# A change to a kernel

A Trainium2 kernel in raw Bass. Each change is traced through the code before it is run; then its result is given, and at the end why.

## The inputs

From the reference program:

~~~python
kernel_name = 'mk_prb_d1_jaxref_r8_b76f73'
~~~

The reference program's inputs, by name, type and shape:

~~~text
L0_attn_u: float32 [4, 512, 128]
L0_attn_W_in: float32 [128, 812]
L0_attn_W_out: float32 [256, 128]
L0_attn_dt_bias: float32 [4]
L0_attn_B_bias: float32 [4, 128]
L0_attn_C_bias: float32 [4, 128]
L0_attn_B_norm_w: float32 [128]
L0_attn_C_norm_w: float32 [128]
L0_attn_D: float32 [4]
L0_ffn_Wr: float32 [128, 16]
L0_ffn_br: float32 [16]
L0_ffn_W1: float32 [16, 128, 512]
L0_ffn_W3: float32 [16, 128, 512]
L0_ffn_W2: float32 [16, 512, 128]
L0_ffn_gamma: float32 [16, 128]
L0_ffn_beta: float32 [16, 128]
~~~

## The kernel

This version passes the check below. Parts that the changes do not touch are left out, as marked.

~~~python
import concourse.bass as bass
from concourse import mybir
from contextlib import ExitStack
def build(nc, A_u, A_Win, A_Wout, A_dtb, A_Bb, A_Cb, A_Bw, A_Cw, A_D, A_Wr, A_br, A_W1, A_W3, A_W2,
          A_gamma, A_beta, A_out):
    fp32, bf16, fp16, i32 = mybir.dt.float32, mybir.dt.bfloat16, mybir.dt.float16, mybir.dt.int32
    ALU = mybir.AluOpType
    ACT = mybir.ActivationFunctionType
    X = mybir.AxisListType.X
    P = 128
    NBATCH, SEQ, DM = A_u.shape
    NT = NBATCH * SEQ // P
    TB = SEQ // P
    T = NT * P
    NH, DS = A_Bb.shape
    DI = A_Wout.shape[0]
    HD = DI // NH
    NA = (A_Win.shape[1] - 2 * DI - 2 * DS - 3 * NH)
    NE, _, F = A_W1.shape
    FC = F // P
    TOPK = 2
    NQ = TOPK * NT
    ZX, BC = 2 * DI, 2 * DS
    NARROW = 3 * NH + NA + NE
    WIDE = ZX + BC
    H = P // 2
    HALVES = (TOPK * T - NE) // H + NE
    NFULL = TOPK * T // P
    NMIX = NE // 2
    assert HALVES - 2 * NFULL <= 2 * NMIX
    NB = NFULL + NMIX
    NU = NFULL + 2 * NMIX
    DUMP = 1 + TOPK * T
    NRES = DUMP + NB * P
    SETS = 4
    HALF = 3
    SLOTS = 2 * HALF
    FIVE, MIXED = 5, 2
    assert T <= 2048 and NA == 32
    assert NB == FIVE * NMIX and 2 * NB == FIVE * NT
    PRE = 8480
# ... lines 42 to 50 stand in the diff
    A_FLOOR = 1e-4
    SUMMED = 8
    ROWS = ((8, 10), (10, 12), (12, 14), (14, 16))
    MAGIC = 1.5 * 2.0 ** 23
    INV_2PI = 0.15915494309189535
    TWO_PI = 6.2831845
    HALF_PI = 1.5707963267948966
    TINY = 1e-37
    NEG = -1e30
    xn_dram = nc.dram_tensor("xn_dram", [T, DM], fp32, kind="Internal").ap()
    l_dram = nc.dram_tensor("l_dram", [NT, NH * P], fp32, kind="Internal").ap()
    e_dram = nc.dram_tensor("e_dram", [NT, NH * P], fp32, kind="Internal").ap()
    res_dram = nc.dram_tensor("res_dram", [NRES, DM], fp32, kind="Internal").ap()
    ctx = ExitStack()
    with ctx:
        def sb(name, shape, dt=fp32):
            return ctx.enter_context(nc.sbuf_tensor(name, shape, dt))
        def sem(name):
            return ctx.enter_context(nc.semaphore(name))
        def sems(name, n):
            return [sem(f"{name}{j}") for j in range(n)]
        bank = [ctx.enter_context(nc.psum_tensor(f"bank{i}", [P, 512], fp32)) for i in range(8)]
        w_up = sb("w_up", [P, SETS, 2, F])
        w2 = sb("w2", [P, SETS, FC, DM])
        gam = sb("gam", [P, SLOTS, DM])
        shift_y = sb("shift_y", [P, SLOTS, DM])
# ... lines 77 to 134 left out
        neg_h = flat_sd[:, 2 * P:4 * P].bitcast(bf16).rearrange("p (h i) -> p h i", i=P)
# ... lines 136 to 158 left out
        ones_h = scratch([P, P], bf16)
# ... lines 160 to 176 left out
        lg, rt, sc1, posb, pick = (scratch([P, NT, NE]) for _ in range(5))
# ... lines 178 to 209 left out
        at_full, at_mix, full_n, mix_n, behind = (scratch([P, 1]) for _ in range(5))
        cmp_f, cmp_m = (scratch([P, NE]) for _ in range(2))
# ... lines 212 to 225 left out
        x_in = sems("x_in", NBATCH)
        win_in, small_in, rest_in, xn_out, l_out = (sem(n) for n in (
            "win_in", "small_in", "rest_in", "xn_out", "l_out"))
# ... lines 229 to 236 left out
        adt_ready, L_psum, L_exp, L_copied, lrow_ready, erow_ready, bet_ready, betn_psum, omb_ready, turns_ready, theta_psum, theta_ready = (
            sem(n) for n in ("adt_ready", "L_psum", "L_exp", "L_copied", "lrow_ready", "erow_ready", "bet_ready", "betn_psum", "omb_ready",
                             "turns_ready", "theta_psum", "theta_ready"))
# ... lines 240 to 242 left out
        pos_used, gidx_ready, sidx_ready, blk_e_ready = (sem(n) for n in (
            "pos_used", "gidx_ready", "sidx_ready", "blk_e_ready"))
# ... lines 245 to 257 left out
        blk_in, gam_in, res_out = sems("f_blk_in", SLOTS), sems("f_gam_in", SLOTS), sems("f_res_out", SLOTS)
# ... lines 259 to 293 left out
        def blocks_of(t):
            b0 = FIVE * (t // 2) + 2 * (t % 2)
            return list(range(b0, b0 + 2 + t % 2))
# ... lines 297 to 299 left out
        def wait_xn(eng, t):
            b = t // TB
            if b in BY_ACT:
                eng.wait_ge(xnA_ready, BY_ACT.index(b) * TB + t % TB + 1)
# ... lines 304 to 306 left out
        def _(sp_):
            x_v = A_u.rearrange("b (j p) d -> p (b j) d", p=P)
            for b in range(NBATCH):
                sp_.dma_start(acc[:, b * TB:(b + 1) * TB, :], x_v[:, b * TB:(b + 1) * TB, :])\
                    .then_inc(x_in[b], 16)
            sp_.dma_start(w_in[:, WIDE:WIDE + NARROW - NE], A_Win[:, WIDE:]).then_inc(win_in, 16)
            sp_.dma_start(w_in[:, WIDE + NARROW - NE:], A_Wr).then_inc(win_in, 16)
            def spread(dst, src, done):
                sp_.dma_start(dst, src.rearrange("(o n) -> o n", o=1).to_broadcast([P, src.shape[0]]))\
# ... lines 316 to 318 left out
            sp_.dma_start(w_in[:, 0:WIDE], A_Win[:, 0:WIDE]).then_inc(rest_in, 16)
            spread(dskip[:, :], A_D, rest_in)
            spread(bias_kq[:, 0, :, :].rearrange("p h n -> p (h n)"), A_Bb.rearrange("h n -> (h n)"), rest_in)
            spread(bias_kq[:, 1, :, :].rearrange("p h n -> p (h n)"), A_Cb.rearrange("h n -> (h n)"), rest_in)
            spread(nw_kq[:, 0, :], A_Bw, rest_in)
            spread(nw_kq[:, 1, :], A_Cw, rest_in)
            sp_.dma_start(w_out[:, :, :], A_Wout.rearrange("(c p) d -> p c d", p=P)).then_inc(rest_in, 16)
            xn_v = xn_dram.rearrange("(t p) d -> p t d", p=P)
            for b in range(NBATCH):
                wait_xn(sp_, (b + 1) * TB - 1)
                sp_.dma_start(xn_v[:, b * TB:(b + 1) * TB, :], xrow[:, b * TB:(b + 1) * TB, :]).then_inc(xn_out, 16)
            def load(u):
                b, slot, old = user(u), u % SETS, u - SETS
                part = u - sets(b)[0]
                e = sp_.value_load(blk_e[0:1, expert(u):expert(u) + 1], min_val=0, max_val=NE - 1)
                if old >= 0:
                    sp_.wait_ge(f["h3_psum"], user(old) + 1)
                for n, w in enumerate((A_W1, A_W3)):
                    sp_.dma_start(w_up[:, slot, n, :], w[bass.ds(e, 1)].rearrange("o d f -> d (o f)"))\
                        .then_inc(up_in[slot], 16)
                again(sp_, f["res_ready"], b - SLOTS + 1)
                lo, hi = (part * H, (part + 1) * H) if mixed(b) else (0, P)
                for v, w in ((gam, A_gamma), (shift_y, A_beta)):
                    sp_.dma_start(v[lo:hi, b % SLOTS, :], w[bass.ds(e, 1), :].to_broadcast([hi - lo, DM]))\
                        .then_inc(gam_in[b % SLOTS], 16)
                if old >= 0:
                    sp_.wait_ge(f["y_psum"], user(old) + 1)
                sp_.dma_start(w2[:, slot, :, :], A_W2[bass.ds(e, 1)].rearrange("o (c p) d -> p (o c) d", p=P))\
                    .then_inc(w2_in[slot], 16)
            sp_.wait_ge(lrow_ready, 1)
            sp_.dma_start(l_dram.rearrange("t (h i) -> (t h) i", i=P), lrow[0:NT * NH, :]).then_inc(l_out, 16)
            sp_.wait_ge(erow_ready, 1)
            sp_.dma_start(e_dram.rearrange("t (h i) -> (t h) i", i=P), erow[0:NT * NH, :]).then_inc(e_out, 16)
            sp_.wait_ge(l_out, 16)
            for q, (t0, t1) in enumerate(ROWS):
                sp_.dma_start(decay[:, t0:t1, :], l_dram[t0:t1, :].unsqueeze(0).to_broadcast([P, t1 - t0, NH * P]))\
                    .then_inc(l_in[q], 16)
            def load_row(t):
                again(sp_, s["qs_ready"], t - 1)
                sp_.dma_start(e_row[:, t % 2, :], e_dram[t:t + 1, :].to_broadcast([P, NH * P])).then_inc(e_in[t % 2], 16)
            sp_.wait_ge(e_out, 16)
            load_row(0)
            load_row(1)
            sp_.wait_ge(blk_e_ready, 1)
            for t in range(NT):
# ... lines 364 to 369 stand in the diff
                if q == 0:
                    for b in range(NB - SLOTS, NB):
                        sp_.wait_ge(res_out[b % SLOTS], 16 * nth(b, SLOTS))
                    sp_.wait_ge(s["sd_ready"], TOPK * T // (NH * P))
                p0, p1 = PARTS[q], PARTS[q + 1]
                for k in range(TOPK):
                    rv = res_dram[1 + k * T:1 + (k + 1) * T, :].rearrange("(t p) d -> p t d", p=P)
                    dst = decay[:, :, :].rearrange("p t c -> p (t c)")[:, k * T:(k + 1) * T]\
                        .rearrange("p (t d) -> p t d", d=DM)
                    sp_.dma_start(dst[:, p0:p1, :], rv[:, p0:p1, :]).then_inc(res_in[q], 16)
            out_v = A_out.rearrange("b (j p) d -> p (b j) d", p=P)
            for q in range(4):
                sp_.wait_ge(fin_ready, q + 1)
                sp_.dma_start(out_v[:, PARTS[q]:PARTS[q + 1], :], acc[:, PARTS[q]:PARTS[q + 1], :])\
                    .then_inc(out_done, 16)
            sp_.wait_ge(out_done, 64)
        @block.gpsimd
        def _(pool):
            g = nc.gpsimd
            n = [0]
            def link(ins):
                n[0] += 1
                ins.then_inc(pool_step, 1)
                pool.wait_ge(pool_step, n[0])
            for m, v in ((ident, 0.0), (ones, 1.0), (tri, 1.0), (low, 1.0), (shift, 0.0), (wrap, 0.0),
                         (mhalf, -0.5), (ident_h, 0.0), (ones_h, 1.0), (tri_h, 1.0), (half_pi, HALF_PI)):
                last = g.memset(m[:, :], v)
            g.memset(neg_h[:, :, :], 0.0)
            link(g.iota(iota_e[:, :], [[1, NE]], base=0, channel_multiplier=0, allow_small_or_imprecise_dtypes=True))
            for m, cmp, fill, b0, cm, step in (
# ... lines 400 to 403 left out
                g.affine_select(out=m[:, :], in_=m[:, :], compare_op=cmp, fill=fill, base=b0,
                                pattern=[[step, P]], channel_multiplier=cm).then_inc(consts_set, 1)
            g.affine_select(out=neg_h[:, :, :], in_=neg_h[:, :, :], compare_op=ALU.is_gt, fill=NEG, base=0,
                            pattern=[[0, NH], [1, P]], channel_multiplier=-1).then_inc(consts_set, 1)
            for b in range(NBATCH):
# ... lines 409 to 459 left out
            for z in (wstate[:, :, :], eL[:, 2]):
                for b in range(NBATCH):
# ... lines 462 to 468 left out
            def cut_rows(t):
                q = [t0 <= t < t1 for t0, t1 in ROWS].index(True)
# ... lines 471 to 478 left out
            def gather(b):
# ... lines 480 to 482 left out
                g.indirect_dma_start(out=blk[:, b % SLOTS, :], out_offset=None, in_=xn_dram,
                                     in_offset=bass.IndirectOffsetOnAxis(ap=gidx[:, entry(b):entry(b) + 1], axis=0))\
                    .then_inc(blk_in[b % SLOTS], 16)
# ... lines 486 to 488 left out
            pool.wait_ge(xn_out, 16 * NBATCH)
# ... lines 490 to 511 left out
            pool.wait_ge(sidx_ready, 1)
# ... lines 513 to 530 left out
            def iteration(t, first, second, blocks):
                b0, b1, b2 = blocks
                if b0 is not None:
                    finish(b0 - 2)
                if first and t > 0:
                    rms_pow(t)
                if b0 is not None:
                    gather(b0 + SLOTS)
                if first and t > 0:
                    rot_sine(t)
                if b0 is not None:
                    store(b0 - 2)
                if t + 1 < NT:
                    square_own(t + 1)
                if b1 is not None:
                    finish(b1 - 2)
                    gather(b1 + SLOTS)
                    store(b1 - 2)
                if b2 is not None:
# ... lines 550 to 552 left out
                if first:
# ... lines 554 to 556 left out
        def _(pe):
            m = nc.tensor.matmul
            pe.wait_ge(consts_set, 8)
            for _ in range(WARM):
                m(bank[7][:, :], ones_h[:, :], neg_h[:, :, :].rearrange("p h i -> p (h i)"), start=True, stop=True)
            per = NT // 2
            for b in range(NBATCH + 1):
                if b < NBATCH:
                    for j in range(TB):
# ... lines 566 to 569 left out
                        if b < 2:
                            m(bank[7][:, 0:256], ones_h[:, :], neg_h[:, 0:2, :].rearrange("p h i -> p (h i)"),
# ... lines 572 to 579 left out
            pe.wait_ge(rest_in, 16 * RESTS)
            for q in range(2 * NBATCH):
# ... lines 582 to 587 left out
            for _ in range(WARM_ROUTING):
                m(bank[1][:, :], ones_h[:, :], neg_h[:, :, :].rearrange("p h i -> p (h i)"), start=True, stop=True)
            pe.wait_ge(both_ready, 1)
            for t in range(NT):
                last = m(bank[1][:, 0:NE], ones_h[:, :], both_h[:, t, :], start=(t == 0), stop=(t == NT - 1))
# ... lines 593 to 595 left out
            W = NT * NH
            b4 = bet.rearrange("p (b j) h -> p b j h", j=TB)
            o4 = bank[3][:, 0:W].rearrange("p (b j h) -> p b j h", j=TB, h=NH)
            m(bank[3][:, 0:W], shift[:, :], bet.rearrange("p t h -> p (t h)"), start=True, stop=False)
            m(o4[:, :, 0:TB - 1, :], wrap[:, :], b4[:, :, 1:TB, :], start=False, stop=True).then_inc(betn_psum, 1)
            pe.wait_ge(adt_ready, 1)
            a_v = adt.rearrange("p t h -> p (t h)")
            m(bank[2][:, 0:W], tri, a_v, start=True, stop=True)
            m(bank[2][:, W:2 * W], low, a_v, start=True, stop=True)
            m(bank[2][:, 2 * W:3 * W], ones, a_v, start=True, stop=True)
            m(bank[2][0:W, 3 * W:3 * W + P], a_v, tri, start=True, stop=True).then_inc(L_psum, 1)
            m(bank[0][:, 0:NT * NE], tri_h[:, :], both_h.rearrange("p t e -> p (t e)"),
              start=True, stop=False)
            for d in range(1, NT):
                last = m(bank[0][:, d * NE:NT * NE], ones_h[:, :],
                  both_h[:, 0:NT - d, :].rearrange("p t e -> p (t e)"), start=False, stop=(d == NT - 1))
            last.then_inc(pos_psum, 1)
            pe.wait_ge(z_ready, 2 * NBATCH)
            def sum_decays(t):
                out = bank[ARMS[t % 3]]
                again(pe, decay_ready, t - 2)
                for h in range(NH):
                    m(out[:, h * P:(h + 1) * P], adt[:, t, h:h + 1].to_broadcast([P, P]), tri,
                      start=(h == 0), stop=False)
                m(out[:, :], ident_h[:, :], neg_h[:, :, :].rearrange("p h i -> p (h i)"),
                  start=False, stop=True).then_inc(arm_psum, 1)
# ... lines 622 to 627 stand in the diff
                m(bank[THETA[b]][:, :], tri, v, start=True, stop=False)
                for d in range(1, TB):
                    last = m(bank[THETA[b]][:, d * P:], ones, v[:, 0:(TB - d) * P], start=False, stop=(d == TB - 1))
                last.then_inc(theta_psum, 1)
            def invert(k):
                pe.wait_ge(hot_ready, k + 1)
                for t in range(NT):
                    q = k * NT + t
                    last = m(bank[6][:, 0:NB], lane_h[k][:, t, :], row_h[:, q, :], start=(q == 0), stop=(q == NQ - 1))
                if k == TOPK - 1:
                    last.then_inc(perm_psum, 1)
            def project_x(t):
                again(pe, s["x_ready"], t)
                again(pe, s["xs_ready"], t)
                again(pe, s["xd_ready"], t)
                m(bank[0][:, 0:DI], xnT[:, t * P:(t + 1) * P], w_in[:, DI:2 * DI], start=True, stop=True)\
                    .then_inc(s["x_psum"], 1)
            def project_bc(t):
                again(pe, s["state_ready"], t - 1)
                m(bank[1][:, 0:BC], xnT[:, t * P:(t + 1) * P], w_in[:, ZX:WIDE], start=True, stop=True)\
                    .then_inc(s["bc_psum"], 1)
            for t in range(SUMMED):
                sum_decays(t)
            sum_turns(0)
            pe.wait_ge(pos_used, 1)
            project_x(0)
            project_bc(0)
            invert(0)
            pe.wait_ge(expert_ready, 1)
            pe.wait_ge(omb_ready, 1)
            nc.tensor.transpose(bank[3][0:1, 0:NU], full_n[0:NU], ident[0:NU, 0:NU]).then_inc(expert_psum, 1)
            sum_turns(1)
            sum_turns(2)
            invert(1)
            sum_turns(3)
# ... lines 663 to 670 stand in the diff
                last.then_inc(s["kT_psum"], 1)
                again(pe, s["y_ready"], t)
                for h in range(NH):
                    last = nc.tensor.transpose(bank[3][:, h * P:(h + 1) * P], kq[:, 1, h, :], ident[:, :])
                last.then_inc(s["qT_psum"], 1)
            def state_product(t):
                pe.wait_ge(s["xs_ready"], t + 1)
                again(pe, s["state_ready"], t)
                for h in range(NH):
                    last = m(bank[1][:, DI + h * HD:DI + (h + 1) * HD], kq[:, 0, h, :], xs_w[:, h, :],
                             start=True, stop=True)
                last.then_inc(s["state_psum"], 1)
            def scores(u):
                pe.wait_ge(s["kT_ready"], u + 1)
                pe.wait_ge(s["qT_ready"], u + 1)
                for h in range(NH):
                    last = m(bank[2][:, h * P:(h + 1) * P], kqT[:, 0, h * P:(h + 1) * P],
                             kqT[:, 1, h * P:(h + 1) * P], start=True, stop=True)
                last.then_inc(s["score_psum"], 1)
            def inter(u):
                again(pe, s["acc_done"], u)
                pe.wait_ge(s["xd_ready"], u + 1)
                for c in range(2):
                    m(bank[3][:, c * P:(c + 1) * P], x_d[:, u % 2, 2 * c:2 * c + 2, :].rearrange("p h d -> p (h d)"),
                      ident[:, :], is_transpose=True, start=(c == 0), stop=False)
                again(pe, s["state_ready"], u)
                pe.wait_ge(s["qs_ready"], u + 1)
                for h in range(NH):
                    lo, c = h % 2 * HD, h // 2 * P
                    last = m(bank[3][lo:lo + HD, c:c + P], state[:, h, :], qs[:, h * P:(h + 1) * P],
                             start=False, stop=False)
                last.then_inc(s["inter_psum"], 1)
# ... lines 703 to 717 left out
            def turn_block(b):
                if exists(b):
                    pe.wait_ge(blk_in[b % SLOTS], 16 * nth(b, SLOTS))
                    again(pe, f["blkT_ready"], b)
                    again(pe, f["turned"], mixes(b - 2))
                    nc.tensor.transpose(bank[6][:, 0:P], blk[:, b % SLOTS, :], ident[:, :])\
                        .then_inc(f["blkT_psum"], 1)
# ... lines 725 to 732 left out
                    u = sets(b)[0]
                    for c in range(FC):
                        last = m(bank[out][:, c * P:(c + 1) * P], w_up[:, u % SETS, n, c * P:(c + 1) * P],
                                 blkT[:, b % 2, :], start=True, stop=True)
                last.then_inc(f[done], 1)
            def rise(b):
                if exists(b):
                    pe.wait_ge(f["blkT_ready"], b + 1)
                    for u in sets(b):
                        pe.wait_ge(up_in[u % SETS], 32 * nth(u, SETS))
                    again(pe, f["gl_ready"], b)
                    up(b, 0, 4, "h1_psum")
                    again(pe, f["hm_ready"], b)
                    up(b, 1, 5, "h3_psum")
            def turn_h(b):
                if mixed(b):
                    pe.wait_ge(f["hm_ready"], b + 1)
                    pe.wait_ge(f["blkT_ready"], min(b + 3, NB))
                    for c in range(FC):
                        last = nc.tensor.transpose(bank[6][:, c * P:(c + 1) * P], hm[:, b % 2, c * P:(c + 1) * P],
                                                   ident[:, :])
                    last.then_inc(f["turned_psum"], 1)
            def down(b):
                if not exists(b):
                    return
                pe.wait_ge(f["hm_ready"], b + 1)
# ... lines 759 to 766 stand in the diff
                    if mixed(b):
                        for k, u in enumerate(sets(b)):
                            last = m(bank[7][k * H:(k + 1) * H, 0:DM], hT[:, c * P + k * H:c * P + (k + 1) * H],
                                     w2[:, u % SETS, c, :], start=(c == 0), stop=(c == FC - 1))
                    else:
                        u = sets(b)[0]
# ... lines 773 to 816 stand in the diff
                    down(b2 - 1)
                    turn_block(b2 + 2)
                if first:
                    state_product(t)
                if ends_:
                    project_out(t - 1)
            weave(iteration)
        @block.scalar
        def _(act):
            a = nc.scalar.activation
            nc.scalar.preload_act_table_set("natural_log_exp_and_others")
            for b in range(NBATCH):
                if b in BY_ACT:
                    act.wait_ge(x_in[b], 16)
                    act.wait_ge(rstd_ready, b + 1)
                    for t in range(b * TB, (b + 1) * TB):
                        a(xrow[:, t, :], acc[:, t, :], ACT.Identity, bias=nmr[:, t:t + 1], scale=rx[:, t:t + 1])\
                            .then_inc(xnA_ready, 1)
                if b:
                    act.wait_ge(xnT_psum, TB * b)
                    a(xnT[:, (b - 1) * SEQ:b * SEQ], bank[b - 1][:, :], ACT.Copy).then_inc(xnT_ready, 1)
            act.wait_ge(xnT_psum, TB * NBATCH)
            a(xnT[:, (NBATCH - 1) * SEQ:], bank[NBATCH - 1][:, :], ACT.Copy).then_inc(xnT_ready, 1)
            per = NT // 2
            for q in range(2):
                act.wait_ge(lg_read, q + 1)
# ... lines 843 to 854 left out
            for q in range(2 * NBATCH):
# ... lines 856 to 867 left out
            a(lrow[0:NT * NH, :], bank[2][0:NT * NH, 3 * NT * NH:3 * NT * NH + P], ACT.Copy).then_inc(lrow_ready, 1)
            act.wait_ge(g_ready, 1)
            a(lnG, gmax, ACT.Ln).then_inc(lng_ready, 1)
            act.wait_ge(lrow_ready, 1)
            a(erow[0:NT * NH, :], lrow[0:NT * NH, :], ACT.Exp).then_inc(erow_ready, 1)
            first_trig = trig[:, 0, :, :].rearrange("p h n -> p (h n)")
            def squares(t):
                act.wait_ge(s["bc_psum"], t + 1)
                again(act, s["k_rot"], 2 * t)
                for n in range(2):
                    a((ang[:, :], first_trig)[n] if t == 0 else flat_rot[:, n * DS:(n + 1) * DS], bank[1][:, n * DS:(n + 1) * DS], ACT.Square,
                      accum_out=ms[:, n:n + 1]).then_inc(s["sq_done"], 1)
            act.wait_ge(lnw_ready, 1)
            for t in range(NT):
                if t == SUMMED + 4:
                    squares(0)
# ... lines 884 to 890 left out
                             bias=lnw[:, t, h:h + 1])
                last.then_inc(decay_ready, 1)
            def sines(t):
                act.wait_ge(theta_ready, (1, 2, NBATCH, NBATCH)[t // TB])
                act.wait_ge(s["sq_done"], 2 * (t + 1) if t == 0 else 2 * t)
                a(ang[:, :], theta[:, t, :], ACT.Abs).then_inc(s["ang_ready"], 1)
                again(act, s["k_rot"], 2 * t)
                again(act, s["rot_pool"], 2 * t)
                a(trig[:, 0, :, :].rearrange("p h n -> p (h n)"), theta[:, t, :], ACT.Sin, scale=TWO_PI)
                act.wait_ge(s["ang_ready"], t + 1)
                a(trig[:, 1, :, :].rearrange("p h n -> p (h n)"), ang[:, :], ACT.Sin, scale=-TWO_PI,
                  bias=half_pi[:, 0:1]).then_inc(s["trig_ready"], 1)
            def out_kq(t):
                act.wait_ge(s["kT_psum"], t + 1)
                a(kqT[:, 0, :], bank[2][:, :], ACT.Copy).then_inc(s["kT_ready"], 1)
                act.wait_ge(s["qT_psum"], t + 1)
                a(kqT[:, 1, :], bank[3][:, :], ACT.Copy).then_inc(s["qT_ready"], 1)
            def weigh(t):
                act.wait_ge(s["x_psum"], t + 1)
                if t == 0:
                    act.wait_ge(wstate_ready, 1)
                again(act, s["state_psum"], t)
                for h in range(NH):
                    last = a(xs_w[:, h, :], bank[0][:, h * HD:(h + 1) * HD], ACT.Copy,
                             scale=wstate[:, t, h:h + 1])
                last.then_inc(s["xs_ready"], 1)
# ... lines 917 to 922 stand in the diff
                last.then_inc(s["xd_ready"], 1)
                again(act, s["intra_psum"], t - 1)
                a(x_w[:, t % 2, :, :].rearrange("p h d -> p (h d)"), bank[0][:, 0:DI], ACT.Copy)\
                    .then_inc(s["x_ready"], 1)
            def out_block(b):
                if exists(b):
                    act.wait_ge(f["blkT_psum"], b + 1)
                    again(act, f["h3_psum"], b - 1)
                    a(blkT[:, b % 2, :], bank[6][:, 0:P], ACT.Copy).then_inc(f["blkT_ready"], 1)
            def silu(b):
                if exists(b):
                    act.wait_ge(f["h1_psum"], b + 1)
                    again(act, f["hm_ready"], b)
                    a(gl, bank[4][:, :], ACT.Silu).then_inc(f["gl_ready"], 1)
            def out_h(b):
                if mixed(b):
# ... lines 939 to 972 stand in the diff
            weave(iteration)
            def weigh_results(q):
                act.wait_ge(res_in[q], 16 * TOPK)
                for t in range(PARTS[q], PARTS[q + 1]):
                    second = decay[:, :, :].rearrange("p t c -> p (t c)")[:, T + t * DM:T + (t + 1) * DM]
                    last = a(second, second, ACT.Copy, scale=wtop[:, 1, t:t + 1])
                last.then_inc(second_ready, 1)
            for q in range(4):
                weigh_results(q)
        @block.vector
        def _(dve):
            v = nc.vector
            tt, ts, stt = v.tensor_tensor, v.tensor_scalar, v.scalar_tensor_tensor
            n = [0]
            def link(ins):
                n[0] += 1
                ins.then_inc(dve_step, 1)
                dve.wait_ge(dve_step, n[0])
            v.memset(state[:, :, :], 0.0)
            v.memset(zer, 0.0)
            def of(b):
                return slice(b * TB, (b + 1) * TB)
            def moments(b):
                dve.wait_ge(x_in[b], 16)
                for t in range(b * TB, (b + 1) * TB):
                    last = v.bn_stats(stats[:, t, :], acc[:, t, :])
# ... lines 999 to 1005 left out
            for b in range(NBATCH):
                moments(b)
            for b in range(NBATCH):
# ... lines 1009 to 1100 left out
            tt(sidx[:, :], v_row, v_neg, ALU.add).then_inc(sidx_ready, 1)
            def cut_turns(b):
                sums, done = bank[THETA[b]], CUT.index(b)
                dve.wait_ge(theta_psum, b + 1)
                cut = turns[:, b * TB:(b + 1) * TB, :].rearrange("p j c -> p (j c)") if b >= 2 else cut_[b]
                ts(cut, sums[:, :], MAGIC, -MAGIC, ALU.add, ALU.add).then_inc(turns_cut, 1)
                dve.wait_ge(turns_cut, done + 1)
                tt(theta[:, b * TB:(b + 1) * TB, :].rearrange("p j c -> p (j c)"), sums[:, :], cut,
                   ALU.subtract).then_inc(theta_ready, 1)
            def diagonal(t):
                dve.wait_ge(decay_ready, t + 1)
                dve.wait_ge(own_ready, t + 1)
                tt(decay[:, t, :], decay[:, t, :], own_sq[:, :, :].rearrange("p h i -> p (h i)"), ALU.add)\
                    .then_inc(decay_done, 1)
            def mean_square(t):
                dve.wait_ge(s["sq_done"], 2 * (t + 1))
                again(dve, s["rms_ready"], t)
                ts(ms[:, :], ms[:, :], 1.0 / DS, EPS, ALU.mult, ALU.add).then_inc(s["ms_ready"], 1)
            def norm_kq(t):
                dve.wait_ge(s["bcw_ready"], t + 1)
                dve.wait_ge(s["rms_ready"], t + 1)
                again(dve, s["state_psum"], t)
                if t == 0:
                    dve.wait_ge(theta_ready, 2)
                for q, done in enumerate(("k0_ready", "q0_ready")):
                    stt(kq[:, q], bc(bn_kq[:, q, :], NH, 0), rms[:, q:q + 1], bias_kq[:, q], ALU.mult, ALU.add)\
                        .then_inc(s[done], 1)
            def weigh_bc(t):
                dve.wait_ge(s["sq_done"], 2 * (t + 1))
                again(dve, s["intra_psum"], t - 1)
                tt(bn_kq, bank[1][:, 0:BC].rearrange("p (q n) -> p q n", n=DS), nw_kq[:, :, :], ALU.mult)\
                    .then_inc(s["bcw_ready"], 1)
            def rot_cosine(t):
                dve.wait_ge(s["k0_ready"], t + 1)
                dve.wait_ge(s["q0_ready"], t + 1)
                dve.wait_ge(s["trig_ready"], t + 1)
                cs = bc(trig[:, 1, :, :], 2, 0)
                x1, x2 = kq[:, :, :, 0:NA], kq[:, :, :, NA:2 * NA]
                tt(rot[:, 0], x1, cs, ALU.mult).then_inc(s["rot_dve"], 1)
                tt(rot[:, 2], x2, cs, ALU.mult).then_inc(s["rot_dve"], 1)
            def rotate(t):
                dve.wait_ge(s["rot_dve"], 2 * (t + 1))
                dve.wait_ge(s["rot_pool"], 2 * (t + 1))
                x1, x2 = kq[:, :, :, 0:NA], kq[:, :, :, NA:2 * NA]
                tt(x1, rot[:, 0], rot[:, 1], ALU.subtract).then_inc(s["k_rot"], 1)
                tt(x2, rot[:, 2], rot[:, 3], ALU.add).then_inc(s["k_rot"], 1)
# ... lines 1147 to 1173 left out
            def product(b):
                if not exists(b):
                    return
                dve.wait_ge(f["h3_psum"], b + 1)
                dve.wait_ge(f["gl_ready"], b + 1)
                again(dve, f["y_psum"], b - 1)
                tt(hm[:, b % 2, :], gl, bank[5][:, :], ALU.mult).then_inc(f["hm_ready"], 1)
            def norm_y(b):
                if not exists(b):
                    return
                dve.wait_ge(f["y_psum"], b + 1)
                v.bn_stats(st6[:, :], bank[7][:, 0:DM]).then_inc(f["st_ready"], 1)
                dve.wait_ge(f["st_ready"], b + 1)
                again(dve, f["rstd_ready"], b)
                v.bn_aggr(mv[:, :], st6[:, :]).then_inc(f["mv_ready"], 1)
                dve.wait_ge(f["mv_ready"], b + 1)
                ts(mv[:, 1:2], mv[:, 1:2], EPS, None, ALU.add).then_inc(f["ve_ready"], 1)
                again(dve, f["res_ready"], b)
                dve.wait_ge(gam_in[b % SLOTS], gammas(b))
                stt(yc[:, :], bank[7][:, 0:DM], mv[:, 0:1], gam[:, b % SLOTS, :],
                    ALU.subtract, ALU.mult).then_inc(f["yc_ready"], 1)
            def shift_block(b):
                if not exists(b):
                    return
                old = b - HALF
                dve.wait_ge(f["rstd_ready"], b + 1)
                dve.wait_ge(f["yc_ready"], b + 1)
                if exists(old):
# ... lines 1202 to 1222 stand in the diff
                    shift_block(b0 - 2)
# ... lines 1224 to 1230 stand in the diff
                if b0 is not None:
                    if first:
                        shift_block(b0 - 2)
                    product(b0)
                if not first:
                    shift_block(b1 - 2)
                if second:
# ... lines 1238 to 1252 stand in the diff
                if b1 is not None and first:
                    shift_block(b1 - 2)
                    product(b1)
                if b2 is not None:
                    norm_y(b2 - 2)
                if t + 1 < NT:
                    diagonal(t + 1)
                if b2 is not None:
                    shift_block(b2 - 2)
                    product(b2)
            weave(iteration)
            d = decay[:, :, :].rearrange("p t c -> p (t c)")
            def add_results(q):
                p0, p1 = PARTS[q], PARTS[q + 1]
                dve.wait_ge(s["acc_done"], p1)
                dve.wait_ge(res_in[q], 16 * TOPK)
                for t in range(p0, p1):
                    last = stt(acc[:, t, :], d[:, t * DM:(t + 1) * DM], wtop[:, 0, t:t + 1], acc[:, t, :],
                               ALU.mult, ALU.add)
                last.then_inc(fin_step, 1)
                dve.wait_ge(fin_step, q + 1)
                dve.wait_ge(second_ready, q + 1)
                both = acc[:, p0:p1, :].rearrange("p t d -> p (t d)")
                tt(both, both, d[:, T + p0 * DM:T + p1 * DM], ALU.add).then_inc(fin_ready, 1)
            add_out(NT - 1)
            for q in range(NBATCH):
# ... lines 1279 to 1298 left out
~~~

## The check

Each version is built for the chip and then run in the instruction-level simulator with its race detector on. The run must end, and the outputs must be finite and agree with the reference within bounds. A version can fail by a data race, a semaphore race, a deadlock, NaN or inf, wrong values, a read of memory that it has not written, or a refusal by the build. The simulator fills memory that was never written with NaN and refuses most reads of bytes that still belong to an earlier tile. The race detector takes semaphore waits and drains, with what follows from them, as order. Queue order serves between TensorE's matmuls and transposes, except in the row-tile case below; on another engine it does not order a compute instruction's write after an earlier compute instruction's read, whatever the distance. It also counts as data races, when nothing orders them, two engines on one PSUM bank and 32-partition quadrant, reads included; two matmuls from different row tiles of one tiling mode into one bank and quadrant; and two Pool instructions in which different Q7 cores both read or both write the same 16 partitions, the cores being counted from each operand's start partition. A wait on an engine's compute instruction covers its earlier compute instructions. Most reads of SBUF or PSUM bytes last written under another tensor's name are refused, padding included.

## Change 1, to the kernel above

~~~diff
--- before.py
+++ after.py
@@ -42,9 +42,10 @@
     RESTS = 7
     WARM = 6
     WARM_ROUTING = 3
+    WARM_BLOCKS = 6
     ARMS = (4, 5, 7)
-    THETA = (4, 5, 7, 3)
-    ARMS_READ = (7, 8, 6, 0)
+    THETA = (4, 5, 2, 3)
+    ARMS_READ = (7, 8, 0, 0)
     CUT = (0, 1, 3, 2)
     Z_BANKS = (6, 7, 2, 3, 4, 5, 6, 7)
     EPS = 1e-5
@@ -364,6 +365,8 @@
                 for b in blocks_of(t):
                     if t >= 2 and b == blocks_of(t)[0]:
                         load_row(t)
+                    if b == 1:
+                        sp_.wait_ge(blk_in[0], 16)
                     for u in sets(b):
                         load(u)
             for q in range(4):
@@ -622,6 +625,8 @@
             def sum_turns(b):
                 pe.wait_ge(turns_ready, b + 1)
                 again(pe, decay_ready, ARMS_READ[b])
+                if THETA[b] == 2:
+                    pe.wait_ge(lrow_ready, 1)
                 if THETA[b] == 3:
                     pe.wait_ge(blk_e_ready, 1)
                 v = turns[:, b * TB:(b + 1) * TB, :].rearrange("p j c -> p (j c)")
@@ -663,8 +668,7 @@
             def turn_kq(t):
                 pe.wait_ge(s["k_rot"], 2 * (t + 1))
                 if t == 0:
-                    pe.wait_ge(lrow_ready, 1)
-                    pe.wait_ge(theta_ready, CUT.index(3) + 1)
+                    pe.wait_ge(theta_ready, NBATCH)
                 again(pe, s["sd_ready"], t)
                 for h in range(NH):
                     last = nc.tensor.transpose(bank[2][:, h * P:(h + 1) * P], kq[:, 0, h, :], ident[:, :])
@@ -759,8 +763,6 @@
                 for u in sets(b):
                     pe.wait_ge(w2_in[u % SETS], 16 * nth(u, SETS))
                 again(pe, f["yc_ready"], b)
-                if b == 0:
-                    pe.wait_ge(theta_ready, NBATCH)
                 if mixed(b):
                     pe.wait_ge(f["turned"], mixes(b) + 1)
                 for c in range(FC):
@@ -773,44 +775,55 @@
                         last = m(bank[7][:, 0:DM], hm[:, b % 2, c * P:(c + 1) * P], w2[:, u % SETS, c, :],
                                  start=(c == 0), stop=(c == FC - 1))
                 last.then_inc(f["y_psum"], 1)
+            def first_blocks():
+                pe.wait_ge(sidx_ready, 1)
+                for _ in range(WARM_BLOCKS):
+                    m(bank[6][:, :], ones_h[:, :], neg_h[:, :, :].rearrange("p h i -> p (h i)"), start=True, stop=True)
+                turn_block(0)
+                pe.wait_ge(theta_ready, 2)
+                rise(0)
+                turn_block(1)
+                rise(1)
+                turn_block(2)
+                down(0)
             def iteration(t, first, second, blocks):
                 b0, b1, b2 = blocks
-                begins, ends_ = t == 0, t == NT
-                if begins:
-                    pe.wait_ge(sidx_ready, 1)
-                    turn_block(b0)
-                    pe.wait_ge(theta_ready, 2)
-                    rise(b0)
-                    turn_block(b0 + 1)
-                    turn_kq(t)
-                    turn_block(b0 + 2)
-                elif first:
+                ends_ = t == NT
+                if t == 0:
+                    first_blocks()
+                    return
+                if first:
                     project_x(t)
                 if ends_:
                     down(b0 - 1)
                 if t >= 2:
                     project_out(t - 2)
-                if first and not begins:
+                if first:
                     project_bc(t)
-                if b0 is not None and not begins:
+                if b0 is not None:
                     rise(b0)
                     turn_h(b0 - 1)
+                if t == 1:
+                    turn_kq(0)
+                    turn_block(b0 + 1)
+                    down(b0 - 1)
+                    state_product(0)
+                    turn_block(b0 + 2)
                 if second:
                     scores(t - 1)
-                if b0 is not None and not ends_ and not begins:
+                if b0 is not None and not ends_ and t > 1:
                     down(b0 - 1)
                     turn_block(b0 + 2)
-                if second:
-                    inter(t - 1)
                 if b1 is not None:
                     rise(b1)
                     turn_h(b1 - 1)
                 if second:
+                    inter(t - 1)
                     intra(t - 1)
                 if b1 is not None:
                     down(b1 - 1)
                     turn_block(b1 + 2)
-                if first and not begins:
+                if first:
                     turn_kq(t)
                 if b2 is not None:
                     rise(b2)
@@ -917,6 +930,7 @@
             def gates(t):
                 tile = gate[:, :, t * P:(t + 1) * P]
                 a(tile, tile, ACT.Silu).then_inc(s["gate_ready"], 1)
+            def move_x(t):
                 again(act, s["inter_psum"], t - 1)
                 for h in range(NH):
                     last = a(x_d[:, t % 2, h, :], bank[0][:, h * HD:(h + 1) * HD], ACT.Copy, scale=dskip[:, h:h + 1])
@@ -939,34 +953,43 @@
                     act.wait_ge(f["turned_psum"], mixes(b) + 1)
                     again(act, f["y_psum"], b - FIVE + 1)
                     a(hT[:, :], bank[6][:, :], ACT.Copy).then_inc(f["turned"], 1)
+            def first_blocks():
+                nc.scalar.preload_act_table_set("silu_and_others")
+                act.wait_ge(rest_in, 16 * RESTS)
+                out_block(0)
+                sines(0)
+                silu(0)
+                out_block(1)
+                weigh(0)
+                silu(1)
+                out_block(2)
+                move_x(0)
+                gates(0)
             def iteration(t, first, second, blocks):
                 b0, b1, b2 = blocks
-                begins = t == 0
-                if begins:
-                    nc.scalar.preload_act_table_set("silu_and_others")
-                    act.wait_ge(rest_in, 16 * RESTS)
+                if t == 0:
+                    first_blocks()
+                    return
                 if first:
                     sines(t)
-                if begins:
+                    squares(t)
+                if t == 1:
+                    silu(b0)
+                    out_kq(0)
+                    out_block(b0 + 1)
+                if first:
                     weigh(t)
                     gates(t)
-                    out_block(b0)
-                    silu(b0)
-                    out_block(b1)
-                    out_kq(t)
-                elif first:
-                    squares(t)
-                    weigh(t)
-                    gates(t)
+                    move_x(t)
                 for b in (b0, b1):
                     if b is not None:
-                        if not (begins and b is b0):
+                        if t > 1 or b == b1:
                             out_block(b + 1)
                             silu(b)
                         out_h(b - 1)
                 if b2 is not None:
                     out_block(b2 + 1)
-                if first and not begins:
+                if first:
                     out_kq(t)
                 if b2 is not None:
                     silu(b2)
@@ -1202,21 +1225,27 @@
                     dve.wait_ge(res_out[old % SLOTS], 16 * nth(old, SLOTS))
                 stt(res[:, b % HALF, :], yc, rstd[:, 0:1], shift_y[:, b % SLOTS, :], ALU.mult, ALU.add)\
                     .then_inc(f["res_ready"], 1)
+            def first_blocks():
+                mean_square(0)
+                cut_turns(0)
+                dve.wait_ge(rest_in, 16 * RESTS)
+                dve.wait_ge(theta_psum, NBATCH)
+                weigh_bc(0)
+                cut_turns(1)
+                norm_kq(0)
+                product(0)
+                rot_cosine(0)
+                cut_turns(3)
+                rotate(0)
+                cut_turns(2)
+                product(1)
+                diagonal(0)
+                diagonal(1)
             def iteration(t, first, second, blocks):
                 b0, b1, b2 = blocks
-                begins = t == 0
-                if begins:
-                    mean_square(t)
-                    cut_turns(0)
-                    dve.wait_ge(rest_in, 16 * RESTS)
-                    dve.wait_ge(theta_psum, NBATCH)
-                    weigh_bc(t)
-                    cut_turns(1)
-                    norm_kq(t)
-                    rot_cosine(t)
-                    cut_turns(3)
-                    rotate(t)
-                    cut_turns(2)
+                if t == 0:
+                    first_blocks()
+                    return
                 if b0 is not None:
                     norm_y(b0 - 2)
                 if not first:
@@ -1224,7 +1253,7 @@
                     norm_y(b1 - 2)
                 if t >= 2:
                     add_out(t - 2)
-                if first and not begins:
+                if first:
                     mean_square(t)
                     weigh_bc(t)
                     norm_kq(t)
@@ -1238,15 +1267,12 @@
                     mask(t - 1)
                 if b1 is not None and first:
                     norm_y(b1 - 2)
-                if begins:
-                    diagonal(0)
-                elif first:
+                if first:
                     rot_cosine(t)
+                if first:
+                    rotate(t)
                 if second and first:
                     fade(t - 1)
-                if first and not begins:
-                    rotate(t)
-                if second and first:
                     carry(t - 1)
                 if second:
                     gate_y(t - 1)
~~~

### Trace

**Step 1: the hunks in order.**
- Constants: adds `WARM_BLOCKS`. Theta group 2 moves from PSUM bank 7 to bank 2, and `ARMS_READ[2]` goes from 6 to 0.
- SP: before block 1's loads there is now a wait for `blk_in[0]` ≥ 16.
- `sum_turns`: waits `lrow_ready` when the bank is 2.
- `turn_kq(0)`: waits `theta_ready` ≥ `NBATCH`; its `lrow_ready` wait is gone.
- `down(0)`: its `theta_ready` wait is gone (bank 7).
- PE: a `first_blocks` replaces iteration 0. `turn_kq(0)`, `down(1)` and `state_product(0)` move into t = 1, after `project_x(1)` and `project_bc(1)`. `inter` moves after `rise(b1)`.
- ACT: `move_x` is split from `gates`. A `first_blocks` is added; `squares(t)` comes right after `sines(t)`, and `out_kq(0)` moves to t = 1.
- DVE: a `first_blocks` with `product(0)`, `product(1)` and both diagonals; `rotate(t)` goes before `fade`.

**Step 2: bank 2 for theta group 2.** Is its old content read before `sum_turns(2)`? The bank held the `L_psum` products. ACT's last read is the `lrow` copy, and `pe.wait_ge(lrow_ready, 1)` covers it and ACT's earlier reads. Any DVE read lies in left-out lines. PE has also passed `decay_ready` ≥ 8 in `sum_turns(1)`, and ACT's decays follow `lnw_ready`. Nothing printed contradicts the order. Afterwards `turn_kq(0)` overwrites banks 2 and 3, and `theta_ready` ≥ 4 means all four cuts are done, including `cut_turns(2)`, which is last in `CUT`.

**Step 3: bank 7 before `down(0)`.** The last arms in bank 7 are t = 2 and t = 5 (`ARMS[t % 3]`), read by ACT's decay loop. `down(0)` waits `hm_ready` ≥ 1. That comes from `product(0)`, which waits `gl_ready` ≥ 1, from an ACT instruction after all the decays. The removed theta wait is not needed, since group 2 no longer sits in bank 7.

**Step 4: the added warm matmuls.** They write bank 6 after `sidx_ready`. The permutation in bank 6 is consumed on the way to `sidx`, though those lines are left out. The operands `ones_h` and `neg_h` are already used by earlier warm matmuls. `turn_block(0)` follows on the same engine, so nothing further is exposed.

**Step 5: can the first blocks hang?**
- PE: `turn_block(0)`; `rise(0)` needs `theta_ready` ≥ 2 and `blkT_ready` ≥ 1; then `turn_block(1)`; `rise(1)` needs `gl_ready` ≥ 1 and `hm_ready` ≥ 1; `turn_block(2)`; `down(0)`.
- ACT: `out_block(0)`, `sines(0)` with `theta_ready` ≥ 1, `silu(0)`, `out_block(1)`, `weigh(0)`, `silu(1)`, `out_block(2)`, `move_x(0)`. Each PE count it needs precedes the PE wait that depends on it.
- DVE: `cut_turns(1)` precedes `product(0)`, so `theta_ready` = 2 arrives before `rise(0)` is needed. `rot_cosine(0)` needs `trig_ready` ≥ 1, from before `silu(0)`.
- SP: `blk_in[0]` reaches 16 by `gather(0)`. The printed loads ahead of the wait are for block 0 only. A later increment of that semaphore is for slot reuse by block 6, and the value stays at or above 16.

No cycle appears.

**Step 6: `ang` reuse on ACT.** `sines(1)` writes `ang` after `sines(0)` read it, and `out_kq(0)` no longer lies between them. Does anything order the write after the read? `silu(1)` waits `h1_psum` ≥ 2. PE's `rise(1)` before it waited `gl_ready` ≥ 1, from `silu(0)`, which is after `sines(0)` on ACT. That chain closes it. `trig` is guarded by `k_rot` ≥ 2 and `rot_pool` ≥ 2.

**Step 7: `project_bc(1)` overwriting tile 0's columns.** It writes `bank[1][:, 0:BC]`, with only `again(pe, s["state_ready"], 0)`, which asks nothing. The readers are `squares(0)` and `weigh_bc(0)`. PE has waited `theta_ready` ≥ 2, from `cut_turns(1)`, which follows `weigh_bc(0)` on DVE. `weigh_bc(0)` had itself waited `sq_done` ≥ 2. The old values are safe.

**Step 8: `state_product(0)` after `project_bc(1)`.** It writes `bank[1][:, DI + h * HD:...]`, the same bank 1 on all partitions. Formerly it ran at the end of iteration 0, ahead of `project_bc(1)`, so the `bc_psum` ≥ 2 wait in `squares(1)` covered it. Now `bc_psum` reaches 2 first. ACT then runs `squares(1)`, reading `bank[1][:, n*DS:...]`, and DVE runs `weigh_bc(1)`, reading `bank[1][:, 0:BC]`. Does PE wait for either before `state_product(0)`? Its waits from `project_bc(1)` onward are:
- `rise(2)`: `blkT_ready` ≥ 3 (`out_block(2)`, before `squares(1)`), `up_in` for sets 2 and 3, `gl_ready` ≥ 2, `hm_ready` ≥ 2. All come from the first blocks or SP.
- `turn_h(1)`: block 1 is not mixed, so nothing.
- `turn_kq(0)`: `k_rot` ≥ 2 and `theta_ready` ≥ 4, both from DVE's first blocks.
- `turn_block(3)`: `blk_in[3]`, `blkT_ready` ≥ 3, and no mixed count yet.
- `down(1)`: `hm_ready` ≥ 2, `w2_in[1]`, `yc_ready` ≥ 1. The last is from `norm_y(0)`, the first call of DVE's iteration 1, ahead of `mean_square(1)` and `weigh_bc(1)`.
- `state_product(0)`: `xs_ready` ≥ 1, from `weigh(0)` in ACT's first blocks; `again(..., state_ready, 0)` asks nothing.

None comes from ACT's `squares(1)` or later, nor from DVE's `weigh_bc(1)`. The first such ACT signal that PE asks for, `blkT_ready` ≥ 4 from `out_block(3)`, is asked by `turn_block(4)`, after `state_product(0)`.

In the other direction, `squares(1)` waits only `bc_psum` ≥ 2 and `k_rot` ≥ 2. `weigh_bc(1)` adds `sq_done` ≥ 4 and no later PE count. So a PE write and an ACT read, and likewise a DVE read, share bank 1 in every quadrant with nothing ordering them. The columns are disjoint, but the Trainium skill's PSUM page says two engines on one bank and quadrant collide even at different addresses.

**Step 9: a middle trip, for contrast.** At t = 4, `project_bc(4)` is followed by `turn_kq(4)`, which waits `k_rot` ≥ 10. That covers `weigh_bc(4)` and `squares(4)` before `state_product(4)`. `state_product(3)` ran before `project_bc(4)`. The gap is confined to t = 1.

**Step 10: does t = 1 run to its end?** `norm_kq(1)` needs `state_psum` ≥ 1, reached once `down(1)` has `yc_ready` ≥ 1, which is earlier on DVE. `silu(2)` needs `h1_psum` ≥ 3, from `rise(2)`. `out_h(2)` needs `turn_h(2)`, whose `blkT_ready` ≥ 5 comes from `out_block(4)`, ahead of it on ACT. The run would not hang here. The values would be right whenever the accesses miss each other in time.

**Step 11: weighing.** The moved `state_product(0)` leaves bank 1 unordered against `squares(1)` and `weigh_bc(1)`, a missing order that holds on every schedule. No hang and no unwritten read was found ahead of it. The forecast is a report of a PSUM bank conflict from the race detector.

Verdict before the run: it fails with a data race (chance of passing: 7 in 100).

### Result

The version failed with a data race.

~~~text
PsumBankConflict: PSUM bank conflict (core 0): PE WRITE(bank1) and the earlier Activation READ(bank1) both use PSUM bank 1, partitions 0-31, and nothing orders them: the earlier instruction is Activation instruction #123 and engine PE is only synchronized with Activation instructions through #117.
Prior Instruction I-4379 : ACT Activation out=[dt.float32@rot_set+128:[[1024, 128], [1, 128]], dt.float32@ms_set+1:[[2, 128], [1, 1]]] in=[dt.float32@bank1_set+128:[[512, 128], [1, 128]], 0, 1, 0] func=ActivationFunctionType.Square  update:S[sq_done]++1
Current Instruction I-2475 :  PE Matmult wait:S[xs_ready]>=1 out=[dt.float32@bank1_set+256:[[512, 128], [1, 64]]] in=[dt.float32@xs_w_set:[[256, 128], [1, 64]], dt.float32@kq_set:[[1024, 128], [1, 128]]] start_tensor_calc=True stop_tensor_calc=True tile_size=(128, 128) tile_position=(0, 0) 
~~~

## Trying a fix

Step 8 found this fault: the PE write to `bank1` at offset 256 is `state_product(0)`, and Activation #123 is the second square of `squares(1)`. A repair can order `squares(1)` and `weigh_bc(1)` before that write; `bcw_ready` ≥ 2 gives both.

~~~diff
--- before.py
+++ after.py
@@ -808,4 +808,5 @@
                     turn_block(b0 + 1)
                     down(b0 - 1)
+                    pe.wait_ge(s["bcw_ready"], 2)
                     state_product(0)
                     turn_block(b0 + 2)
~~~

`weigh_bc(1)` raises `bcw_ready` to 2 after reading bank 1 and waiting `sq_done` ≥ 4, so both readers precede the PE write. It needs `project_bc(1)` and signals from the first blocks; `norm_y(0)` ahead of it needs `down(0)`. The wait for `state_psum` comes only in `norm_kq(1)`, so no cycle forms. The next increment follows `project_bc(2)`, hence the wait. The remaining risk is a fault later in trip 1 or in left-out lines. Chance of passing: 85 in 100.

The patched version passed the check.

The run confirms that `bcw_ready` ≥ 2 removes the conflict and that the full check passes; the patched version was not run on a chip. The patch cures the fault and keeps every hunk of the change. It gives up the overlap of `state_product(0)` with `squares(1)` and `weigh_bc(1)`. The forecast's "only in `norm_kq(1)`" is too wide: ACT's `weigh(1)` has `again(act, s["state_psum"], t)` too, after `squares(1)` on ACT, so it adds no cycle. For DVE it speaks only for the printed lines, since the body of `carry` is left out.

## Why change 1 failed

The rule is in both the message and the Trainium skill's PSUM page: two engines in one bank and quadrant collide even at disjoint columns. Before the change, `state_product(0)` ended iteration 0, ahead of `project_bc(1)`, so the readers' wait for `bc_psum` covered its write as well. The page measures an error and wrong reads, so a chip is at risk whenever the accesses overlap (not run).

The trace in hindsight. Step 8 decided it: it listed PE's waits between `project_bc(1)` and `state_product(0)` and found none that follows `squares(1)`. The message confirms the ACT pair; the DVE pair of the same step stands by the code but was not reported. One detail of step 1 is false: `down(1)` did not move into t = 1, since the kernel before the change already ran it there as `down(b0 - 1)` with b0 = 2; the verdict does not rest on it. Steps 2 and 4 rested partly on left-out lines, for DVE's reads of bank 2 and the use of the permutation in bank 6, and step 8 took from such lines which blocks are mixed. Step 10's finding that t = 1 runs to its end holds for the patched version too. Its pass leaves no checker fault in the doubts of steps 2 to 6; it settles nothing about a chip.

To carry over. When a matmul group is moved past another group that writes the same PSUM bank and quadrant, check that the readers on other engines released by the other group's semaphore are ordered against the moved write, even at disjoint columns.
